# A change to a kernel

A Trainium2 kernel in raw Bass. Each change is traced through the code before it is run; then its result is given, and at the end why.

## The inputs

The reference program's inputs, by name, type and shape:

~~~text
L0_attn_x: float32 [2, 2048, 256]
L0_attn_W_q: float32 [256, 256]
L0_attn_W_k: float32 [256, 256]
L0_attn_W_v: float32 [256, 256]
L0_attn_W_o: float32 [256, 256]
L0_ffn_w_router: float32 [256, 16]
L0_ffn_w_fc: float32 [16, 256, 128]
L0_ffn_w_gate: float32 [16, 256, 128]
L0_ffn_w_proj: float32 [16, 128, 256]
L0_c: float32 [2, 256]
L0_wmod: float32 [256, 1536]
L1_attn_Wq: float32 [256, 256]
L1_attn_Wk: float32 [256, 256]
L1_attn_Wv: float32 [256, 256]
L1_attn_Wo: float32 [256, 256]
L1_ffn_W_qkv: float32 [256, 768]
L1_ffn_b_qkv: float32 [768]
L1_ffn_W_gate: float32 [256, 8]
L1_ffn_b_gate: float32 [8]
L1_ffn_W_experts: float32 [8, 256, 256]
L1_ffn_b_experts: float32 [8, 256]
L1_c: float32 [2, 256]
L1_wmod: float32 [256, 1536]
~~~

## The kernel

This version passes the check below. Parts that the changes do not touch are left out, as marked.

~~~python
from collections import namedtuple
from contextlib import ExitStack
import numpy as np
import concourse.bass as bass
from concourse import mybir
ALU = mybir.AluOpType
ACT = mybir.ActivationFunctionType
AX = mybir.AxisListType
F32 = mybir.dt.float32
BF16 = mybir.dt.bfloat16
F32R = mybir.dt.float32r
I32 = mybir.dt.int32
U32 = mybir.dt.uint32
ds = bass.ds
P = 128
B, T, D = 2, 2048, 256
NH, HD = 16, 16
NT = B * T // P
TPB = T // P
G = 512
TPG = G // P
GPB = T // G
KH = D // P
HG = 4
NHG = NH // HG
AUG = HD + 1
# ... lines 27 to 31 left out
XROWS = SHIFT0 + LOROWS
HROWS = 64
PAIRS = 2
# ... lines 35 to 38 left out
EPS_LN, EPS_LIN = 1e-5, 1e-6
HALF = D // 2
NHH = NH // KH
# ... lines 42 to 63 left out
def load_and_modulate(nc, m, io):
    with ExitStack() as ctx:
        sb, pb, sem = allocators(ctx, nc, "mod")
# ... lines 67 to 74 left out
        rows = pb("mod_rows", [P, 2 * B, 512])
# ... lines 76 to 160 left out
    sb, pb, sem = allocators(ctx, nc, tag)
# ... lines 162 to 189 left out
        for half in range(KH):
# ... lines 191 to 195 left out
def ln_shift(nc, act, m, ln, n, b, layer, which, h_free=lambda: None, slot=0):
    act.wait_ge(ln.zT_ready, n + 1)
    h_free()
    for half in range(KH):
        shift = m.modv[:, layer, 2 * which, half, ds(b, 1)]
        scale = m.modv[:, layer, 2 * which + 1, half, ds(b, 1)]
# ... lines 202 to 204 left out
    sb, pb, sem = allocators(ctx, nc, tag)
# ... lines 206 to 216 left out
def split_store(sync, io, sp, n, b, q, paired):
    for a in range(4):
        sync.wait_ge(sp.lo_ready, n * 4 + a + 1)
        r = a % 2
        for part, (dram, row0) in enumerate((((io.q_hi, 0), (io.q_lo, NSHIFT)), ((io.k_hi, 0), (io.k_lo, 0)))[a // 2]):
            rows = dram[ds(b, 1)].rearrange("a h c t -> (a h) c t")[:, row0:row0 + HD, ds(q * G, G)]
# ... lines 223 to 226 left out
            sync.dma_start(dst, sp.parts[:, a, part].bitcast(F32)).then_inc(sp.stored, 16)
def store_values(sync, io, va, v_copied, v_stored, n, b, q):
    sync.wait_ge(v_copied, n * 2 + 2)
    for g in range(NHG):
        dst = io.v_rows[ds(b, 1), g].rearrange("a p t n -> (a p) t n")[:, ds(q * TPG, TPG)]
        sync.dma_start(dst, va[:, :, g * VROW:(g + 1) * VROW]).then_inc(v_stored, 16)
def project_layer0(nc, m, io):
    with ExitStack() as ctx:
        sb, pb, sem = allocators(ctx, nc, "qkv0")
        ln, sp = ln_buffers(ctx, nc, "qkv0", ring=2), split_buffers(ctx, nc, "qkv0")
        w_qk = sb("w_qk", [P, KH, 4 * P])
        w_v = sb("w_v", [P, KH, D])
        cos, sin = sb("cos", [P, T]), sb("sin", [P, T])
        prod = sb("prod", [P, 4, G])
        va = sb("va", [P, TPG, NH * AUG])
        qk_ps = pb("qk_ps", [P, 4, G])
        v_ps = pb("v_ps", [P, TPG, D])
        loaded, ones_set = sem("loaded"), sem("ones_set")
        qk_ready, v_ready, v_copied, v_stored = sem("qk_ready"), sem("v_ready"), sem("v_copied"), sem("v_stored")
# ... lines 246 to 248 left out
        def _(sync):
            sync.dma_start(w_qk[:], io.l0_wqk).then_inc(loaded, 16)
            sync.dma_start(w_v[:], io.l0_wv).then_inc(loaded, 16)
            sync.dma_start(cos[:], io.cos).then_inc(loaded, 16)
            sync.dma_start(sin[:], io.sin).then_inc(loaded, 16)
# ... lines 254 to 258 left out
            sync.wait_ge(v_stored, B * GPB * 16 * NHG)
            sync.wait_ge(sp.stored, B * GPB * 16 * 4 * NPART)
        @block.gpsimd
        def _(pool):
            nc.gpsimd.memset(va[:].rearrange("p t (h c) -> p (t h) c", c=AUG)[:, :, HD:AUG], 1.0).then_inc(ones_set, 1)
        @block.vector
        def _(dve):
# ... lines 266 to 268 left out
            dve.wait_ge(loaded, 64)
            dve.wait_ge(m.x_loaded[1], 16)
            with dve.Fori(0, B) as b:
                with dve.Fori(0, GPB) as q:
# ... lines 273 to 277 left out
                    for a in range(2):
                        dve.wait_ge(qk_ready, n * 4 + 2 * a + 2)
                        dve.wait_ge(sp.whole_ready, n * 4 + 2 * a)
                        for r, (src, by) in enumerate(((0, c), (1, s), (0, s), (1, c))):
                            nc.vector.tensor_tensor(prod[:, r], qk_ps[:, 2 * a + src], by, ALU.mult).then_inc(prod_ready, 1)
# ... lines 283 to 285 left out
                        nc.vector.tensor_tensor(sp.whole[:, 2 * a + 1], prod[:, 2], prod[:, 3], ALU.add).then_inc(sp.whole_ready, 1)
# ... lines 287 to 289 left out
        def _(act):
# ... lines 291 to 293 left out
            with act.Fori(0, B) as b:
                with act.Fori(0, GPB) as q:
# ... lines 296 to 301 left out
                    act.wait_ge(v_stored, n * (16 * NHG))
                    for pair in range(2):
# ... lines 304 to 306 left out
                        nc.scalar.activation(dst, src, ACT.Copy).then_inc(v_copied, 1)
# ... lines 308 to 310 left out
        def _(pe):
            ln_tensor(nc, pe, m, ln, 0)
            pe.wait_ge(loaded, 64)
            with pe.Fori(0, B * GPB // 2) as i:
                for slot in range(2):
# ... lines 316 to 325 left out
                    pe.wait_ge(v_copied, n * 2)
# ... lines 327 to 341 left out
def softmax_attention(nc, m, io, tag, zero_slots=False):
    with ExitStack() as ctx:
        sb, pb, sem = allocators(ctx, nc, tag)
# ... lines 345 to 358 left out
        o_ps = pb("o_ps", [P, G])
# ... lines 360 to 363 left out
        s_ready, exp_done, pv_done = sem("s_ready"), sem("exp_done"), sem("pv_done")
# ... lines 365 to 367 left out
        o_copied, inv_ready = sem("o_copied"), sem("inv_ready")
# ... lines 369 to 385 left out
        def load_q(eng, it, j):
            for half in range(2):
                row = half * HROWS
                for row0, rows, dram in ((0, HD, q_hi), (HD, HD, q_hi), (SHIFT0, LOROWS, q_lo)):
                    src = dram[ds(it, 1), j // GPB, half].rearrange("a c p t -> (a c) p t")
                    eng.dma_start(q_raw[row + row0:row + row0 + rows, j % QR],
                                  src[:, :, (j % GPB) * G:(j % GPB + 1) * G]).then_inc(q_loaded[j % QR], 16)
        def load_k(eng, it, g):
            for half in range(2):
                row = half * HROWS
                for row0, dram in ((0, k_hi), (HD, k_lo), (SHIFT0 + NSHIFT, k_hi)):
                    src = dram[ds(it, 1), g, half].rearrange("a c p t -> (a c) p t")
                    eng.dma_start(k_raw[row + row0:row + row0 + HD, g % 2], src).then_inc(k_loaded[g % 2], 16)
        def load_v(eng, it, g):
            eng.dma_start(v_sb[:, g % 2], vd[ds(it, 1), g].rearrange("a p t n -> (a p) t n")).then_inc(v_loaded[g % 2], 16)
        def store_shift(eng, n, j):
# ... lines 402 to 404 left out
            for part in range(NSHIFT):
                for half in range(2):
# ... lines 407 to 409 left out
                    eng.dma_start(dst, src[part:part + 1, half]).then_inc(shift_stored, 16)
        @block.sync
        def _(sync):
# ... lines 413 to 430 left out
            for r in range(QR):
                sync.wait_ge(q_loaded[r], NQ * (B * NHG * GPB // QR + (r < 3)))
# ... lines 433 to 437 left out
        def _(pool):
# ... lines 439 to 441 left out
            if zero_slots:
# ... lines 443 to 445 left out
                pool.wait_ge(exp_done, KT * HG)
# ... lines 447 to 451 left out
        def _(pe):
            def maxima(used, r, j, k, it2):
# ... lines 454 to 460 left out
                pair, tile, part = k // (TPG * GPB), k // GPB % TPG, k % GPB
                for half in range(2):
                    rows = slice(half * HROWS, half * HROWS + XROWS)
# ... lines 464 to 469 left out
            def scores(n, j, u, h, first=False):
                c = n * EXPS + u * HG + h
                if u == 0 and h == 0:
                    pe.wait_ge(shift_stored, NSH * (n + 1))
                if j == 0 and u == 0 and h < SB:
                    if not first:
                        pe.wait_ge(exp_done, n * EXPS)
                else:
                    pe.wait_ge(exp_done, c - SB + 1)
                pair, rows = h // 2, slice(h % 2 * HROWS, h % 2 * HROWS + XROWS)
                nc.tensor.matmul(s_ps[:, (j * EXPS + u * HG + h) % SB], k_sb[rows, j // GPB % 2, pair, u * P:(u + 1) * P],
                                 q_sb[rows, j % QR, pair], start=True, stop=True).then_inc(s_ready, 1)
            def values(n, j, u, it):
                pe.wait_ge(exp_done, n * EXPS + (u + 1) * HG)
                if u == 0:
                    pe.wait_ge(o_copied, n)
                    if j % GPB == 0:
                        g = j // GPB
                        pe.wait_ge(v_loaded[g % 2], 16 * (it * (NG // 2) + g // 2 + 1))
                for h in range(HG):
                    last = nc.tensor.matmul(o_ps[32 * h:32 * h + AUG], v_sb[:, j // GPB % 2, u, h * AUG:(h + 1) * AUG],
                                            probs[:, u % 2, h], start=(u == 0), stop=(u == KT - 1))
                last.then_inc(pv_done, 1)
            def turn_result(n, used, r):
                pe.wait_ge(o_copied, n + 1)
# ... lines 495 to 533 left out
        def _(act):
            def exps(n, j, u, h):
                c = n * EXPS + u * HG + h
                act.wait_ge(s_ready, c + 1)
                nc.scalar.activation(probs[:, u % 2, h], s_ps[:, (j * EXPS + u * HG + h) % SB], ACT.Exp,
                                     scale=float(HD) ** -0.5).then_inc(exp_done, 1)
            def copy_result(n, it, j):
                act.wait_ge(pv_done, (n + 1) * KT)
                act.wait_ge(slot_ready, result_ready(it, j))
                nc.scalar.activation(o_sb[:], o_ps[:], ACT.Copy).then_inc(o_copied, 1)
# ... lines 544 to 557 left out
            act.wait_ge(s_ready, NIT * NB * EXPS + SB)
        @block.vector
        def _(dve):
# ... lines 561 to 563 left out
            def row_maxima(n, j, s, taken):
                if s == 0:
                    dve.wait_ge(slot_taken, taken)
                    for half in range(2):
                        parts = part_max[:, j % 2, :, half].rearrange("p (a c) -> p a c", c=GPB)
                        ins = nc.vector.reduce_max(row_max[:, half * PAIRS * TPG:(half + 1) * PAIRS * TPG], parts, AX.X)
                    ins.then_inc(rowmax_step, 1)
# ... lines 571 to 582 left out
            def divide(n, it, j, used, r):
                heads = max_ps[:, r, 0].rearrange("p (t h c) -> p t h c", t=TPG, h=HG)
                dve.wait_ge(slot_ready, used + 1)
                nc.vector.reciprocal(inv[:], heads[:, :, :, HD]).then_inc(inv_ready, 1)
                dve.wait_ge(inv_ready, n + 1)
                dst = att[:, ds(it, 1), j // GPB, (j % GPB) * TPG:(j % GPB + 1) * TPG].rearrange("p a t (h c) -> p (a t) h c", h=HG)
                nc.vector.tensor_tensor(dst, heads[:, :, :, 0:HD], inv[:].unsqueeze(3).broadcast_to([P, TPG, HG, HD]),
                                        ALU.mult).then_inc(slot_taken, 1)
            nc.vector.memset(o_ps[:], 0.0).then_inc(o_zeroed, 1)
# ... lines 592 to 610 left out
    sb, pb, sem = allocators(ctx, nc, tag)
# ... lines 612 to 621 left out
        for half in range(KH):
# ... lines 623 to 628 left out
        for kh in range(KH):
# ... lines 630 to 633 left out
def wo_scalar(nc, act, wo, n):
    act.wait_ge(wo.a_turned, n + 1)
    act.wait_ge(wo.y_ready, n * 2)
    for half in range(KH):
        nc.scalar.activation(wo.aT[:, half], wo.aT_ps[:, half], ACT.Copy).then_inc(wo.aT_copied, 1)
def wo_vector(nc, dve, m, wo, n, b, layer):
    for pair in range(2):
        dve.wait_ge(wo.y_ready, n * 2 + pair + 1)
        gate = m.gates[:, layer, 0, ds(b, 1)].broadcast_to([P, 2, D])
        nc.vector.tensor_tensor(wo.y[:, 2 * pair:2 * pair + 2], wo.y_ps[:, 2 * pair:2 * pair + 2], gate, ALU.mult).then_inc(wo.y_scaled, 1)
    for pair in range(2):
        dve.wait_ge(wo.y_scaled, n * 2 + pair + 1)
        xs = m.x[:, ds(n * TPG + 2 * pair, 2)]
        nc.vector.tensor_tensor(xs, xs, wo.y[:, 2 * pair:2 * pair + 2], ALU.add).then_inc(wo.x_added, 1)
# ... lines 648 to 650 left out
    sb, pb, sem = allocators(ctx, nc, tag)
# ... lines 652 to 659 left out
def route_vector(nc, dve, m, rt, n, logits_ps, bias=None):
    E = rt.E
    done = [0]
    def step(ins):
        ins.then_inc(rt.step, 1)
# ... lines 665 to 699 left out
def finish_attention0_and_route(nc, m, io):
    with ExitStack() as ctx:
        sb, pb, sem = allocators(ctx, nc, "post0")
        ln, wo, rt = ln_buffers(ctx, nc, "post0"), wo_buffers(ctx, nc, "post0"), route_buffers(ctx, nc, "post0", E0)
        w_router = sb("w_router", [P, KH, E0])
        logits_ps = pb("logits_ps", [P, TPG, E0])
        loaded, z_kept, routed = sem("loaded"), sem("z_kept"), sem("routed")
# ... lines 707 to 709 left out
        def _(sync):
            sync.dma_start(wo.w[:], io.l0_wo).then_inc(wo.w_loaded, 16)
            sync.dma_start(w_router[:], io.w_router).then_inc(loaded, 16)
        LAST = B * GPB - 1
        @block.tensor
        def _(pe):
# ... lines 716 to 728 left out
            pe.wait_ge(loaded, 16)
# ... lines 730 to 738 left out
        def _(act):
            def copy_attention(n):
# ... lines 741 to 743 left out
                nc.scalar.activation(wo.a[:].rearrange("p t (g c) -> p g t c", g=NHG), src, ACT.Copy).then_inc(wo.a_ready, 1)
            def shift_and_keep(n):
                ln_shift(nc, act, m, ln, n, n // GPB, 0, 1, lambda: act.wait_ge(rt.logits_ready, n))
                act.wait_ge(ln.z_ready, n * TPG + TPG)
                nc.scalar.activation(m.z_all[:, ds(n * TPG, TPG)], ln.z[:], ACT.Copy).then_inc(z_kept, 1)
# ... lines 749 to 783 left out
def dispatch(nc, m, io):
    with ExitStack() as ctx:
        sb, pb, sem = allocators(ctx, nc, "disp")
        S = 2 * TPB
# ... lines 788 to 790 left out
        before = [sb(f"before{i}", [P, B, S, E0]) for i in range(2)]
# ... lines 792 to 808 left out
        def _(dve):
            n = [0]
            def step_done(*instructions):
                for ins in instructions:
                    ins.then_inc(step, 1)
# ... lines 814 to 841 left out
        def _(pool):
# ... lines 843 to 850 left out
            pool.wait_ge(rows_put, 16 * B * 2 * TPB)
def run_experts(nc, m, io):
    with ExitStack() as ctx:
        sb, pb, sem = allocators(ctx, nc, "moe")
        ET = B * CAP // P
        NSL = B * CAP
        rows = sb("rows", [P, 2, ET, D])
        w_gf = sb("w_gf", [P, 2, KH, 2 * HID])
        w_pr = sb("w_pr", [P, 2, D])
        hT = sb("hT", [P, KH, NSL])
# ... lines 861 to 864 left out
        loaded = [sem(f"loaded{r}") for r in range(2)]
# ... lines 866 to 871 left out
        def _(sync):
            def load(e, r):
                sync.dma_start(rows[:, r], tiles(io.slot_rows)[ds(e, 1)].rearrange("a p t d -> (a p) t d")).then_inc(loaded[r], 16)
                sync.dma_start(w_gf[:, r], io.w_gate_fc[ds(e, 1)].rearrange("a p k n -> (a p) k n")).then_inc(loaded[r], 16)
                sync.dma_start(w_pr[:, r], io.w_proj[ds(e, 1)].rearrange("a p n -> (a p) n")).then_inc(loaded[r], 16)
# ... lines 877 to 892 left out
        def _(pe):
            def turn(e, i, r):
                pe.wait_ge(loaded[r], 48 * (i + 1))
# ... lines 896 to 900 left out
            def expert(i, r, last_one=False):
# ... lines 902 to 904 left out
                for v in range(2):
                    for kh in range(KH):
                        last = nc.tensor.matmul(gf_ps[:, v], w_gf[:, r, kh, v * HID:(v + 1) * HID], hT[:, kh],
# ... lines 908 to 924 left out
        def _(act):
            def shift(e):
                act.wait_ge(turned, e + 1)
                act.wait_ge(gf_ready, e * 2)
                for half in range(KH):
                    for b in range(B):
                        cols = slice(b * CAP, (b + 1) * CAP)
                        nc.scalar.activation(hT[:, half, cols], rT_ps[:, half, cols], ACT.Identity,
                                             bias=m.modv[:, 0, 2, half, b:b + 1],
                                             scale=m.modv[:, 0, 3, half, b:b + 1]).then_inc(h_ready, 1)
# ... lines 935 to 944 left out
        def _(dve):
            with dve.Fori(0, E0 // 2) as i:
                for r in range(2):
# ... lines 948 to 951 left out
                    nc.vector.tensor_tensor(hid[:], act_gate[:], gf_ps[:, 1], ALU.mult).then_inc(hid_ready, 1)
                    dve.wait_ge(stored[r], i * 16)
                    for b in range(B):
                        dve.wait_ge(y_ready, e * 2 + b + 1)
                        gate = m.gates[:, 0, 1, b].unsqueeze(1).broadcast_to([P, 2, D])
                        nc.vector.tensor_tensor(y[:, r, 2 * b:2 * b + 2], y_ps[:, 2 * b:2 * b + 2], gate, ALU.mult).then_inc(y_scaled, 1)
def linear_attention(nc, m, io):
    with ExitStack() as ctx:
        sb, pb, sem = allocators(ctx, nc, "lin")
        ln = ln_buffers(ctx, nc, "lin")
        HV = NHH * AUG
        HW = P // HG
        qk_ps = pb("qk_ps", [P, 4, G])
        kv_ps = pb("kv_ps", [P, 2 * D])
        o_ps = pb("o_ps", [P, NHG, P])
# ... lines 967 to 977 stand in the diff
        kv_state = sb("kv_state", [P, 2, NHH, HW])
        o_sb = sb("o_sb", [P, NHG, P])
        den = sb("den", [P, NH])
        got = sb("got", [P, TPG, 2, D])
        rows_in = [sem(f"rows_in{t}") for t in range(TPG)]
# ... lines 983 to 989 stand in the diff
        st_ready, st_masked, st_added, den_step = sem("st_ready"), sem("st_masked"), sem("st_added"), sem("den_step")
        block = ctx.enter_context(nc.Block())
        TB1 = TPB + 1
# ... lines 993 to 1000 stand in the diff
            nc.gpsimd.memset(va[:].rearrange("p r (h c) -> p (r h) c", c=AUG)[:, :, HD:AUG], 1.0).then_inc(ones_set, 1)
            for tile in range(NT):
                t = tile % TPG
                if t == 0 and tile > 0:
                    pool.wait_ge(row_added, 2 * tile)
                for k in range(2):
                    nc.gpsimd.indirect_dma_start(
                        out=got[:, t, k], out_offset=None, in_=io.slot_out,
                        in_offset=bass.IndirectOffsetOnAxis(ap=m.get_at[:, tile // TPB, k, tile % TPB:tile % TPB + 1], axis=0),
                        bounds_check=SLOTS - 1, oob_is_err=False).then_inc(rows_in[t], 16)
        Q_HALVES, K_HALVES = (0, 1), (2, 3)
        @block.tensor
# ... lines 1013 to 1024 stand in the diff
                for g in range(NHG):
                    last = nc.tensor.transpose(turn_ps[:, g], o_sb[:, g], m.ident[:])
                last.then_inc(o_turned, 1)
            def project(halves):
                for a in halves:
                    for kh in range(KH):
                        last = nc.tensor.matmul(qk_ps[:, a], w_qk[:, kh, a * P:(a + 1) * P], ln.hT[:, kh],
# ... lines 1032 to 1038 stand in the diff
            with pe.Fori(0, B) as b:
                with pe.Fori(0, GPB) as q:
                    n = group_of(b, q)
# ... lines 1042 to 1084 stand in the diff
                        if half == 0:
                            pe.wait_ge(st_added, b * TB1 + q * TPG + TPG + 1)
                        else:
                            pe.wait_ge(wo.a_ready, (n + 1) * TPG)
                        for t in range(TPG):
                            last = nc.tensor.transpose(ln.zT[:, half, t * P:(t + 1) * P], ln.z[:, t, half * P:(half + 1) * P], m.ident[:])
                    last.then_inc(ln.zT_ready, 1)
                    wo_turn(nc, pe, m, wo, n, n * TPG + TPG)
                    pe.wait_ge(ln.h_ready, (n + 2) * KH)
                    project(K_HALVES)
# ... lines 1095 to 1140 stand in the diff
                        dve.wait_ge(rows_in[t], 32 * (n + 1))
                    else:
                        dve.wait_ge(row_added, n * 2 * TPG + t + 1)
                    x = m.x[:, ds(tile + t, 1)].rearrange("p a d -> p (a d)")
                    p = m.top_p[:, ds(b, 1), k, ds(tile % TPB + t, 1)].rearrange("p a t -> p (a t)")
                    nc.vector.scalar_tensor_tensor(x, got[:, t, k], p, x, ALU.mult, ALU.add).then_inc(row_added, 1)
            def relu(halves, n, first):
                for i, a in enumerate(halves):
                    dve.wait_ge(qk_ready, n * 4 + first + i + 1)
                    nc.vector.tensor_scalar(qkT[:, a], qk_ps[:, a], 0.0, EPS_LIN, ALU.max, ALU.add).then_inc(qk_copied, 1)
            def divide(n, t):
                c = n * TPG + t
                heads = turn_ps.rearrange("p g (h c) -> p (g h) c", c=HW)
                dve.wait_ge(o_turned, c + 1)
                nc.vector.tensor_scalar(den[:], heads[:, :, HD], EPS_LIN, None, ALU.add).then_inc(den_step, 1)
                dve.wait_ge(den_step, c * 2 + 1)
                nc.vector.reciprocal(den[:], den[:]).then_inc(den_step, 1)
                dve.wait_ge(den_step, c * 2 + 2)
                if t == 0:
                    dve.wait_ge(wo.a_turned, n)
                nc.vector.tensor_tensor(wo.a[:, t].rearrange("p (h c) -> p h c", c=HD), heads[:, :, 0:HD],
                                        den[:].unsqueeze(2).broadcast_to([P, NH, HD]), ALU.mult).then_inc(wo.a_ready, 1)
            def group(b, q, last_one=False):
                n = group_of(b, q)
# ... lines 1165 to 1192 stand in the diff
                        divide(n, t - 1)
                    if t < 2 and not last_one:
                        add_rows(n + 1, b_next, tile, t)
                    if t == 2:
                        if not last_one:
                            dve.wait_ge(row_added, (n + 2) * 2 * TPG)
                        ln_stats(nc, dve, m, ln, n + 1, tile)
                divide(n, TPG - 1)
                relu(K_HALVES, n + 1, 0)
                wo_vector(nc, dve, m, wo, n, b, 1)
            for k in range(2):
                add_rows(0, 0, 0, k)
# ... lines 1205 to 1211 stand in the diff
                    dve.wait_ge(o_ready, b * TPB)
                nc.vector.memset(kv_state[:], 0.0).then_inc(st_added, 1)
                with dve.Fori(0, GPB - (b == B - 1)) as q:
                    group(b, q)
            group(B - 1, GPB - 1, last_one=True)
def project_layer1_ffn(nc, m, io):
    with ExitStack() as ctx:
        sb, pb, sem = allocators(ctx, nc, "ffn1")
        ln, sp, rt = ln_buffers(ctx, nc, "ffn1", ring=2), split_buffers(ctx, nc, "ffn1"), route_buffers(ctx, nc, "ffn1", E1)
# ... lines 1221 to 1223 left out
        va = sb("va", [P, TPG, NH * AUG])
# ... lines 1225 to 1229 left out
        qk_ps = pb("qk_ps", [P, 4, G])
# ... lines 1231 to 1233 left out
        loaded, ones_set = sem("loaded"), sem("ones_set")
        qk_ready, v_ready, v_copied, v_stored = sem("qk_ready"), sem("v_ready"), sem("v_copied"), sem("v_stored")
# ... lines 1236 to 1240 left out
        def _(sync):
            for dst, src in ((w_qkv, io.w_qkv), (b_qk, io.b_qk), (b_v, io.b_v), (w_gate, io.w_gate1), (b_gate, io.b_gate1),
                             (w_exp, io.w_exp), (b_exp, io.b_exp)):
                sync.dma_start(dst[:], src).then_inc(loaded, 16)
            with sync.Fori(0, B) as b:
                with sync.Fori(0, GPB) as q:
                    n = group_of(b, q)
                    store_values(sync, io, va, v_copied, v_stored, n, b, q)
                    split_store(sync, io, sp, n, b, q, paired=False)
            sync.wait_ge(v_stored, B * GPB * 16 * NHG)
            sync.wait_ge(sp.stored, B * GPB * 16 * 4 * NPART)
        @block.gpsimd
        def _(pool):
            nc.gpsimd.memset(va[:].rearrange("p t (h c) -> p (t h) c", c=AUG)[:, :, HD:AUG], 1.0).then_inc(ones_set, 1)
        @block.tensor
        def _(pe):
            ln_tensor(nc, pe, m, ln, 0)
            pe.wait_ge(loaded, 7 * 16)
            with pe.Fori(0, B * GPB // 2) as i:
                for slot in range(2):
                    n = 2 * i + slot
                    hT = ln.hT[:, slot * KH:(slot + 1) * KH]
                    pe.wait_ge(ln.h_ready, n * KH + KH)
                    for t in range(TPG):
                        for kh in range(KH):
                            last = nc.tensor.matmul(logits_ps[:, t], hT[:, kh, t * P:(t + 1) * P], w_gate[:, kh],
# ... lines 1267 to 1285 left out
                    pe.wait_ge(v_copied, n * 2 + 2)
# ... lines 1287 to 1303 left out
        def _(act):
            act.wait_ge(loaded, 7 * 16)
# ... lines 1306 to 1308 left out
            with act.Fori(0, B) as b:
                with act.Fori(0, GPB) as q:
# ... lines 1311 to 1314 left out
                    for a in range(4):
                        act.wait_ge(qk_ready, n * 4 + a + 1)
                        nc.scalar.activation(sp.whole[:, a], qk_ps[:, a], ACT.Identity, bias=b_qk[:, a:a + 1]).then_inc(sp.whole_ready, 1)
# ... lines 1318 to 1321 left out
                    nc.scalar.activation(combT[:], combT_ps, ACT.Copy).then_inc(combT_copied, 1)
# ... lines 1323 to 1325 left out
        def _(dve):
            ln_stats(nc, dve, m, ln, 0, 0)
            ln_normalize(nc, dve, m, ln, 0, 0, lambda: None)
            dve.wait_ge(loaded, 7 * 16)
            dve.wait_ge(ones_set, 1)
            with dve.Fori(0, B) as b:
                with dve.Fori(0, GPB) as q:
# ... lines 1333 to 1335 left out
                    for k in range(2):
                        nc.vector.tensor_tensor(shares[:, k], rt.hot[:, k],
                                                rt.top[:, :, k:k + 1].broadcast_to([P, TPG, E1]), ALU.mult).then_inc(share_ready, 1)
                    dve.wait_ge(share_ready, n * 2 + 2)
                    nc.vector.tensor_tensor(comb[:], shares[:, 0], shares[:, 1], ALU.add).then_inc(comb_ready, 1)
                    dve.wait_ge(v_stored, n * (16 * NHG))
                    for pair in range(2):
                        dve.wait_ge(v_ready, n * 2 + pair + 1)
                        for t in (2 * pair, 2 * pair + 1):
                            ins = nc.vector.tensor_tensor(va[:, t].rearrange("p (h c) -> p h c", c=AUG)[:, :, 0:HD],
                                                          v_ps[:, t].rearrange("p (h c) -> p h c", c=HD),
                                                          b_v[:].rearrange("p (h c) -> p h c", c=HD), ALU.add)
                        ins.then_inc(v_copied, 1)
# ... lines 1349 to 1352 left out
                    for t in range(TPG):
# ... lines 1354 to 1359 left out
                        for e in range(E1):
# ... lines 1361 to 1363 left out
                            nc.vector.scalar_tensor_tensor(acc[:, t], qk_ps[:, e // 2, (e % 2) * D:(e % 2 + 1) * D], comb[:, t, e:e + 1],
                                                           acc[:, t], ALU.mult, ALU.add).then_inc(acc_step, 1)
                    dve.wait_ge(acc_step, (n + 1) * TPG * NACC)
                    gate = m.gates[:, 1, 1, ds(b, 1)].broadcast_to([P, TPG, D])
                    nc.vector.tensor_tensor(acc_g[:], acc[:], gate, ALU.mult).then_inc(gated, 1)
                    dve.wait_ge(gated, n + 1)
                    xs = m.x[:, ds(n * TPG, TPG)]
                    nc.vector.tensor_tensor(xs, xs, acc_g[:], ALU.add).then_inc(x_added, 1)
                    dve.wait_ge(x_added, n + 1)
def add_attention_and_store(nc, m, io):
    with ExitStack() as ctx:
        sb, pb, sem = allocators(ctx, nc, "end")
# ... lines 1376 to 1380 left out
        def _(dve):
            for n in range(B * GPB):
# ... lines 1383 to 1386 left out
                for t in range(TPG):
                    ins = nc.vector.tensor_tensor(scaled[:, n % 2, t].rearrange("p (g c) -> p g c", g=NHG), src[:, t],
                                                  m.gates[:, 1, 1, b].rearrange("p (g c) -> p g c", g=NHG), ALU.mult)
                ins.then_inc(y_scaled, 1)
                dve.wait_ge(y_scaled, n + 1)
                xs = m.x[:, n * TPG:(n + 1) * TPG]
                nc.vector.tensor_tensor(xs, xs, scaled[:, n % 2], ALU.add).then_inc(y_added, 1)
# ... lines 1394 to 1401 left out
def declare_state(nc, ctx):
    sb, _, sem = allocators(ctx, nc, "all")
# ... lines 1404 to 1407 left out
    m.ident, m.ident_b = sb("ident", [P, P]), sb("ident_b", [P, P], BF16)
    m.triu, m.triu_b = sb("triu", [P, P]), sb("triu_b", [P, P], BF16)
# ... lines 1410 to 1412 left out
    m.top_p, m.top_e = sb("top_p", [P, B, 2, TPB]), sb("top_e", [P, B, 2, TPB])
    m.get_at = sb("get_at", [P, B, 2, TPB], I32)
    m.chosen = sb("chosen", [P, B, 2, TPB, E0], BF16)
    return m
def build_program(nc, tensors, out):
    dram = lambda name, shape, dt=F32: nc.dram_tensor(name, shape, dt).ap()
    io = named(out=out, **tensors,
               q_hi=dram("q_hi", [B, NH, HD, T]), q_lo=dram("q_lo", [B, NH, LOROWS, T]),
               k_hi=dram("k_hi", [B, NH, HD, T]), k_lo=dram("k_lo", [B, NH, HD, T]),
               shift=dram("shift", [P, CUTS]),
               v_rows=dram("v_rows", [B, NHG, P, TPB, VROW]),
               slot_rows=dram("slot_rows", [SLOTS, D]), slot_out=dram("slot_out", [SLOTS, D]))
    with ExitStack() as ctx:
# ... lines 1426 to 1428 left out
        with nc.sbuf_tensor("z_all", [P, NT, D], F32) as z_all:
            m.z_all = z_all
            with nc.sbuf_tensor("att0", [P, B, NHG, TPB, HG * HD], F32) as att:
# ... lines 1432 to 1437 left out
        with nc.sbuf_tensor("att1", [P, B, NHG, TPB, HG * HD], F32) as att:
# ... lines 1439 to 1441 left out
def host_layout(inputs):
    f = lambda name: np.ascontiguousarray(inputs[name])
    halves = lambda w: np.ascontiguousarray(w.reshape(KH, P, -1).transpose(1, 0, 2))
    pairs = lambda w: w.reshape(NH, HD // 2, 2, D).transpose(2, 0, 1, 3).reshape(D, D)
    pos = np.arange(T, dtype=np.float32)[None, :]
    freq = np.exp(np.float32(-np.log(10000.0)) * np.arange(0, HD, 2, dtype=np.float32) / np.float32(HD)).astype(np.float32)
    angle = np.tile(freq, NH)[:, None] * pos
    pi = np.arange(P)
    out = {
        "x": f("L0_attn_x").reshape(B * T, D),
        "c_t": np.stack([f("L0_c").T.reshape(KH, P, B), f("L1_c").T.reshape(KH, P, B)]).transpose(2, 0, 1, 3),
        "wmod": np.stack([halves(f("L0_wmod")), halves(f("L1_wmod"))], axis=1),
        "l0_wqk": halves(np.concatenate([pairs(f("L0_attn_W_q")), pairs(f("L0_attn_W_k"))]).T),
        "l0_wv": halves(f("L0_attn_W_v").T),
        "l0_wo": halves(f("L0_attn_W_o").T),
        "w_router": halves(f("L0_ffn_w_router")),
        "w_gate_fc": np.concatenate([f("L0_ffn_w_gate").reshape(E0, KH, P, HID), f("L0_ffn_w_fc").reshape(E0, KH, P, HID)],
# ... lines 1459 to 1465 stand in the diff
        "b_v": np.broadcast_to(f("L1_ffn_b_qkv")[2 * D:], (P, D)),
        "w_gate1": halves(f("L1_ffn_W_gate")),
        "b_gate1": np.broadcast_to(f("L1_ffn_b_gate"), (P, E1)),
        "w_exp": halves(f("L1_ffn_W_experts").transpose(1, 0, 2).reshape(D, E1 * D)),
        "b_exp": f("L1_ffn_b_experts"),
# ... lines 1471 to 1476 stand in the diff
    }
    return {k: np.ascontiguousarray(v) for k, v in out.items()}
def kernel(**inputs):
    import concourse.bacc as _bacc
    from concourse.bass_utils import run_bass_kernel_spmd as _run
    nc = _bacc.Bacc("TRN2", target_bir_lowering=False, num_devices=1)
    arrays = host_layout({k: np.asarray(v) for k, v in inputs.items()})
    tensors = {name: nc.dram_tensor(f"in_{name}", a.shape, mybir.dt.from_np(a.dtype), kind="ExternalInput").ap()
               for name, a in arrays.items()}
    build_program(nc, tensors, nc.dram_tensor("out", [B * T, D], F32, kind="ExternalOutput").ap())
    r = _run(nc, [{f"in_{k}": v for k, v in arrays.items()}], core_ids=[0])
    return r.results[0]["out"].reshape(B, T, D)
~~~

## The check

Each version is built for the chip and then run in the instruction-level simulator with its race detector on. The run must end, and the outputs must be finite and agree with the reference within bounds. A version can fail by a data race, a semaphore race, a deadlock, NaN or inf, wrong values, a read of memory that it has not written, or a refusal by the build. The simulator fills memory that was never written with NaN and refuses most reads of bytes that still belong to an earlier tile. The race detector takes semaphore waits and drains, with what follows from them, as order. Queue order serves between TensorE's matmuls and transposes, except in the row-tile case below; on another engine it does not order a compute instruction's write after an earlier compute instruction's read, whatever the distance. It also counts as data races, when nothing orders them, two engines on one PSUM bank and 32-partition quadrant, reads included; two matmuls from different row tiles of one tiling mode into one bank and quadrant; and two Pool instructions in which different Q7 cores both read or both write the same 16 partitions, the cores being counted from each operand's start partition. A wait on an engine's compute instruction covers its earlier compute instructions. Most reads of SBUF or PSUM bytes last written under another tensor's name are refused, padding included.

## Change 1, to the kernel above

~~~diff
--- before.py
+++ after.py
@@ -967,11 +967,11 @@
         st_ps = ln.zT[:, 0, 0:NH * AUG]
         turn_ps = ln.zT[:, 1].rearrange("p (g n) -> p g n", n=P)
         wo = wo_buffers(ctx, nc, "lin", qk_ps[:, 0:2], ln.zT[:].rearrange("p a n -> p (a n)").rearrange("p (t d) -> p t d", d=D))
-        w_qk, w_kv = sb("w_qk", [P, KH, 2 * D]), sb("w_kv", [P, KH, 2 * D])
-        head_of = sb("head_of", [P, NHH])
+        w_qk, w_v = sb("w_qk", [P, KH, 2 * D]), sb("w_v", [P, KH, D])
+        head_of, parity = sb("head_of", [P, NHH]), sb("parity", [P, 2])
         qkT = sb("qkT", [P, 4, G])
-        q_wide = sb("q_wide", [P, 2, 2, NHH, P])
-        masked = sb("masked", [P, 2, NHH, P])
+        q_one = sb("q_one", [P, 2, 2, G])
+        masked = sb("masked", [P, 2, HG, 4, P])
         k_tok = sb("k_tok", [P, 2, D])
         va = sb("va", [P, 2, NH * AUG])
         kv_new = sb("kv_new", [P, 2, HV])
@@ -983,7 +983,7 @@
         row_added = sem("row_added")
         loaded, ones_set = sem("loaded"), sem("ones_set")
         qk_ready, qk_copied = sem("qk_ready"), sem("qk_copied")
-        wide_ready = (sem("wide_ready0"), sem("wide_ready1"))
+        one_ready, state_read = sem("one_ready"), sem("state_read")
         kv_ready, k_copied, v_copied = sem("kv_ready"), sem("k_copied"), sem("v_copied")
         o_copied, o_turned = sem("o_copied"), sem("o_turned")
         s_ready, masked_ready, o_ready = sem("s_ready"), sem("masked_ready"), sem("o_ready")
@@ -993,8 +993,9 @@
         @block.sync
         def _(sync):
             sync.dma_start(w_qk[:], io.l1_wqk).then_inc(loaded, 16)
-            sync.dma_start(w_kv[:], io.l1_wkv).then_inc(loaded, 16)
+            sync.dma_start(w_v[:], io.l1_wv).then_inc(loaded, 16)
             sync.dma_start(head_of[:], io.head_of).then_inc(loaded, 16)
+            sync.dma_start(parity[:], io.parity).then_inc(loaded, 16)
             sync.dma_start(wo.w[:], io.l1_wo).then_inc(loaded, 16)
         @block.gpsimd
         def _(pool):
@@ -1013,12 +1014,38 @@
         def _(pe):
             def tokens_kv(n, t):
                 c = n * TPG + t
+                tok = slice(t * P, (t + 1) * P)
                 pe.wait_ge(k_copied, c)
                 pe.wait_ge(v_copied, c)
                 for kh in range(KH):
-                    last = nc.tensor.matmul(kv_ps[:], ln.hT[:, kh, t * P:(t + 1) * P], w_kv[:, kh],
-                                            start=(kh == 0), stop=(kh == KH - 1))
+                    nc.tensor.matmul(kv_ps[:, 0:D], ln.hT[:, kh, tok], w_v[:, kh], start=(kh == 0), stop=(kh == KH - 1))
+                if t == 0:
+                    pe.wait_ge(qk_copied, n * 4 + 2)
+                for half in range(2):
+                    last = nc.tensor.transpose(kv_ps[:, D + half * P:D + (half + 1) * P], qkT[:, 2 + half, tok], m.ident[:])
                 last.then_inc(kv_ready, 1)
+            def scores(n, t):
+                tok = slice(t * P, (t + 1) * P)
+                if t == 0:
+                    pe.wait_ge(qk_copied, n * 4 + 4)
+                    pe.wait_ge(one_ready, n * 2 + 2)
+                else:
+                    pe.wait_ge(masked_ready, (n * TPG + t) * 2)
+                for half in range(2):
+                    for r in range(HG):
+                        rows = slice(32 * r, 32 * r + 32)
+                        last = nc.tensor.matmul(qk_ps[:, r, half * 2 * P:(half + 1) * 2 * P], qkT[rows, 2 + half, tok],
+                                                q_one[rows, half, :, tok], start=True, stop=True, skip_group_check=True)
+                last.then_inc(s_ready, 1)
+            def values(c, t, part):
+                pe.wait_ge(masked_ready, c * 2 + part + 1)
+                for g in (part, 2 + part):
+                    for h in range(HG):
+                        hh = g * HG + h
+                        last = nc.tensor.matmul(o_ps[HW * h:HW * h + AUG, g], va[:, t % 2, hh * AUG:(hh + 1) * AUG],
+                                                masked[:, t % 2, 2 * part + h // 2, g // 2 * 2 + h % 2], start=False, stop=True,
+                                                skip_group_check=True)
+                return last
             def turn_sums(c):
                 pe.wait_ge(o_copied, c + 1)
                 pe.wait_ge(wo.a_ready, c)
@@ -1032,7 +1059,7 @@
                                                 start=(kh == 0), stop=(kh == KH - 1))
                     last.then_inc(qk_ready, 1)
             ln_tensor(nc, pe, m, ln, 0)
-            pe.wait_ge(loaded, 64)
+            pe.wait_ge(loaded, 80)
             pe.wait_ge(ones_set, 1)
             pe.wait_ge(ln.h_ready, KH)
             project(K_HALVES)
@@ -1042,43 +1069,34 @@
                     pe.wait_ge(wo.aT_copied, n * KH)
                     project(Q_HALVES)
                     tokens_kv(n, 0)
+                    scores(n, 0)
                     for t in range(TPG):
                         c = n * TPG + t
                         tok = slice(t * P, (t + 1) * P)
-                        if t == 0:
-                            pe.wait_ge(qk_copied, n * 4 + 4)
-                        for half in range(2):
-                            pe.wait_ge(wide_ready[half], c + 1)
-                            for g in range(2):
-                                last = nc.tensor.matmul(qk_ps[:, 2 * half + g], qkT[:, 2 + half, tok],
-                                                        q_wide[:, t % 2, half, g * HG:(g + 1) * HG].rearrange("p h n -> p (h n)"),
-                                                        start=True, stop=True)
-                            last.then_inc(s_ready, 1)
                         if t + 1 < TPG:
                             tokens_kv(n, t + 1)
-                        if t > 0:
-                            turn_sums(c - 1)
-                        pe.wait_ge(o_copied, c)
-                        pe.wait_ge(st_added, b * TB1 + q * TPG + t + 1)
+                        pe.wait_ge(k_copied, c + 1)
                         pe.wait_ge(v_copied, c + 1)
-                        for g in range(NHG):
-                            half, h0 = g // 2, g % 2 * HG
-                            nc.tensor.matmul(o_ps[:, g], kv_state[:, half, h0:h0 + HG].rearrange("p h c -> p (h c)"),
-                                             qkT[:, half, tok], start=True, stop=False, skip_group_check=True)
-                            if g % 2 == 0:
-                                pe.wait_ge(masked_ready, c * 2 + half + 1)
-                            for h in range(HG):
-                                hh = g * HG + h
-                                last = nc.tensor.matmul(o_ps[HW * h:HW * h + AUG, g], va[:, t % 2, hh * AUG:(hh + 1) * AUG],
-                                                        masked[:, half, h0 + h], start=False, stop=True, skip_group_check=True)
-                        last.then_inc(o_ready, 1)
-                        pe.wait_ge(k_copied, c + 1)
+                        pe.wait_ge(st_masked, c)
                         if t == 0:
                             pe.wait_ge(wo.y_scaled, n * 2)
                         for half in range(2):
                             last = nc.tensor.matmul(st_ps[:, half * HV:(half + 1) * HV], k_tok[:, t % 2, half * HALF:(half + 1) * HALF],
                                                     va[:, t % 2, half * HV:(half + 1) * HV], start=True, stop=True)
                         last.then_inc(st_ready, 1)
+                        if t > 0:
+                            turn_sums(c - 1)
+                        pe.wait_ge(o_copied, c)
+                        pe.wait_ge(st_added, b * TB1 + q * TPG + t + 1)
+                        for g in range(NHG):
+                            half, h0 = g // 2, g % 2 * HG
+                            last = nc.tensor.matmul(o_ps[:, g], kv_state[:, half, h0:h0 + HG].rearrange("p h c -> p (h c)"),
+                                                    qkT[:, half, tok], start=(g == 0), stop=False, skip_group_check=True)
+                        last.then_inc(state_read, 1)
+                        values(c, t, 0)
+                        if t + 1 < TPG:
+                            scores(n, t + 1)
+                        values(c, t, 1).then_inc(o_ready, 1)
                     turn_sums(n * TPG + TPG - 1)
                     pe.wait_ge(ln.z_ready, (n + 2) * TPG)
                     for half in range(KH):
@@ -1095,46 +1113,39 @@
                     wo_project(nc, pe, wo, n)
         @block.scalar
         def _(act):
-            def widen(t):
-                for h in range(NHH):
-                    ins = nc.scalar.activation(q_wide[:, t % 2, 1, h], qkT[:, 1, t * P:(t + 1) * P], ACT.Copy, scale=head_of[:, h:h + 1])
-                ins.then_inc(wide_ready[1], 1)
+            def part_heads(n):
+                for half in range(2):
+                    act.wait_ge(qk_copied, n * 4 + 3 + half)
+                    for one in range(2):
+                        ins = nc.scalar.activation(q_one[:, half, one], qkT[:, half], ACT.Copy, scale=parity[:, one:one + 1])
+                    ins.then_inc(one_ready, 1)
             def copy_sums(c):
                 act.wait_ge(o_ready, c + 1)
                 act.wait_ge(o_turned, c)
                 nc.scalar.activation(o_sb[:], o_ps[:], ACT.Copy).then_inc(o_copied, 1)
             act.wait_ge(ones_set, 1)
-            act.wait_ge(loaded, 64)
+            act.wait_ge(loaded, 80)
             ln_root(nc, act, m, ln, 0)
             ln_shift(nc, act, m, ln, 0, 0, 1, 0)
             with act.Fori(0, B) as b:
                 with act.Fori(0, GPB) as q:
                     n = group_of(b, q)
                     b_next, _ = next_group(b, q)
-                    act.wait_ge(qk_copied, n * 4 + 4)
-                    widen(0)
+                    part_heads(n)
                     for t in range(TPG):
                         c = n * TPG + t
                         act.wait_ge(kv_ready, c + 1)
                         nc.scalar.activation(va[:, t % 2].rearrange("p (h c) -> p h c", c=AUG)[:, :, 0:HD],
-                                             kv_ps[:, D:2 * D].rearrange("p (h c) -> p h c", c=HD), ACT.Copy).then_inc(v_copied, 1)
+                                             kv_ps[:, 0:D].rearrange("p (h c) -> p h c", c=HD), ACT.Copy).then_inc(v_copied, 1)
+                        nc.scalar.activation(k_tok[:, t % 2], kv_ps[:, D:2 * D], ACT.Copy).then_inc(k_copied, 1)
                         if t > 0:
                             copy_sums(c - 1)
-                        if t + 1 < TPG:
-                            widen(t + 1)
                     ln_root(nc, act, m, ln, n + 1)
                     copy_sums(n * TPG + TPG - 1)
                     ln_shift(nc, act, m, ln, n + 1, b_next, 1, 0)
                     wo_scalar(nc, act, wo, n)
         @block.vector
         def _(dve):
-            def widen(t):
-                nc.vector.tensor_tensor(q_wide[:, t % 2, 0],
-                                        qkT[:, 0, t * P:(t + 1) * P].unsqueeze(1).broadcast_to([P, NHH, P]),
-                                        head_of[:].unsqueeze(2).broadcast_to([P, NHH, P]), ALU.mult).then_inc(wide_ready[0], 1)
-            def tokens_k(n, t):
-                dve.wait_ge(v_copied, n * TPG + t + 1)
-                nc.vector.tensor_scalar(k_tok[:, t % 2], kv_ps[:, 0:D], 0.0, EPS_LIN, ALU.max, ALU.add).then_inc(k_copied, 1)
             def add_rows(n, b, tile, k):
                 for t in range(TPG):
                     if k == 0:
@@ -1165,28 +1176,24 @@
                 b_next, tile = next_group(b, q)
                 dve.wait_ge(o_ready, n * TPG)
                 relu(Q_HALVES, n, 2)
-                dve.wait_ge(qk_copied, n * 4 + 3)
-                widen(0)
-                tokens_k(n, 0)
                 for t in range(TPG):
                     c = n * TPG + t
-                    for half in range(2):
-                        dve.wait_ge(s_ready, c * 2 + half + 1)
-                        nc.vector.tensor_tensor(masked[:, half],
-                                                qk_ps[:, 2 * half:2 * half + 2].rearrange("p g (h n) -> p (g h) n", n=P),
+                    dve.wait_ge(s_ready, c + 1)
+                    for part in range(2):
+                        banks = slice(2 * part, 2 * part + 2)
+                        nc.vector.tensor_tensor(masked[:, t % 2, banks].rearrange("p r e n -> p (r e) n"),
+                                                qk_ps[:, banks].rearrange("p r (e n) -> p (r e) n", n=P),
                                                 m.triu[:].unsqueeze(1).broadcast_to([P, NHH, P]), ALU.mult).then_inc(masked_ready, 1)
-                    if t + 1 < TPG:
-                        widen(t + 1)
-                        tokens_k(n, t + 1)
                     if t == TPG - 1:
                         ln_normalize(nc, dve, m, ln, n + 1, tile, lambda: None)
                     dve.wait_ge(st_ready, c + 1)
+                    dve.wait_ge(st_added, b * (TPB + 1) + q * TPG + t + 1)
                     nc.vector.tensor_tensor(kv_new[:].rearrange("p a (h c) -> p a h c", c=AUG),
                                             st_ps.rearrange("p (a h c) -> p a h c", a=2, c=AUG),
                                             head_of[:].unsqueeze(1).unsqueeze(3).broadcast_to([P, 2, NHH, AUG]),
                                             ALU.mult).then_inc(st_masked, 1)
                     dve.wait_ge(st_masked, c + 1)
-                    dve.wait_ge(o_ready, c + 1)
+                    dve.wait_ge(state_read, c + 1)
                     state = kv_state[:, :, :, 0:AUG]
                     nc.vector.tensor_tensor(state, state, kv_new[:].rearrange("p a (h c) -> p a h c", c=AUG), ALU.add).then_inc(st_added, 1)
                     if t > 0:
@@ -1205,7 +1212,7 @@
             dve.wait_ge(row_added, 2 * TPG)
             ln_stats(nc, dve, m, ln, 0, 0)
             ln_normalize(nc, dve, m, ln, 0, 0, lambda: None)
-            dve.wait_ge(loaded, 64)
+            dve.wait_ge(loaded, 80)
             relu(K_HALVES, 0, 0)
             for b in range(B):
                 if b:
@@ -1459,7 +1466,7 @@
                                     axis=3).transpose(0, 2, 1, 3),
         "w_proj": f("L0_ffn_w_proj"),
         "l1_wqk": halves(np.concatenate([f("L1_attn_Wq"), f("L1_attn_Wk")]).T),
-        "l1_wkv": halves(np.concatenate([f("L1_attn_Wk"), f("L1_attn_Wv")]).T),
+        "l1_wv": halves(f("L1_attn_Wv").T),
         "l1_wo": halves(f("L1_attn_Wo").T),
         "w_qkv": halves(f("L1_ffn_W_qkv")),
         "b_qk": f("L1_ffn_b_qkv")[:2 * D].reshape(4, P).T,
@@ -1471,6 +1478,7 @@
         "ident": np.eye(P, dtype=np.float32),
         "triu": (pi[:, None] <= pi[None, :]).astype(np.float32),
         "iota": np.tile(np.arange(E0, dtype=np.float32), (P, 1)),
+        "parity": (pi[:, None] // HD % 2 == np.arange(2)[None, :]).astype(np.float32),
         "head_of": (pi[:, None] // HD == np.arange(NHH)[None, :]).astype(np.float32),
         "cos": np.cos(angle).astype(np.float32),
         "sin": np.sin(angle).astype(np.float32),
~~~

### Trace

1. Diff by hunk.
   - Buffers: `w_kv` becomes `w_v`; `parity` [P,2] is new; `q_wide` becomes `q_one` [P,2,2,512]; `masked` grows to [P,2,4,4,128].
   - Semaphores: `wide_ready` pair goes; `one_ready`, `state_read` come.
   - Loads: `io.l1_wv` and `io.parity`, five DMAs on `loaded`, waits 64 to 80.
   - PE: `tokens_kv` writes V to `kv_ps[:, 0:D]` and transposes K into `kv_ps[:, D:]`; new `scores` (32-row tiles, `qk_ps` banks 0 to 3) and `values`; the `st_ps` product moves ahead of the state product; `start=(g == 0)`.
   - ACT: `part_heads` replaces `widen`; ACT now writes `k_tok` too.
   - DVE: `widen` and `tokens_k` go; masks are made per pair of banks; waits on `st_added` and `state_read`.
   - Host: `l1_wv`, `parity`.

2. Loads and space. The DMAs are w_qk, w_v, head_of, parity, wo.w: 5 × 16 = 80, and PE, ACT and DVE all wait for the full 80, so no partial count is used. Per partition: `q_wide` 16384 B to `q_one` 8192; `masked` 8192 to 16384; `w_kv` 4096 to `w_v` 2048; `parity` adds 8. The total shrinks.

3. Do the row tiles of `scores` share a bank? `qk_ps[:, r, half * 2 * P:...]` has 512 fp32 per index, one 2 KiB bank. Row tile r writes only bank r, in both halves (columns 0:256, then 256:512). The Trainium skill's PSUM page makes two row tiles in one bank the hazard; bank 0 sees only row tile 0. The second half's `start=True` clears bits, not data, and nothing accumulates there. `last` is r=3 of half 1; the TensorE page says matmuls complete in program order, so `s_ready` covers all eight.

4. Operand shapes in `scores`. lhsT `qkT[rows, 2 + half, tok]` is [32,128]; rhs `q_one[rows, half, :, tok]` is [32,2,128], 256 elements with unit inner step; the output is [128,256]. Starts 0, 32, 64, 96 are row-tile positions. The counts agree, though the output has one free dim and the rhs two; the Trainium skill does not say that these must match in rank.

5. Are the heads indexed right? In a half, partitions 32r..32r+31 hold heads 2r and 2r+1; `parity` (pi//16 % 2) keeps one. So bank r, column block half·2+one, is head half·8+2r+one. DVE keeps that as `masked[:, t % 2, r, e]`. `values` takes hh = 4g+h from `2 * part + h // 2, g // 2 * 2 + h % 2`. For g=3, h=2: part 1, r=3, e=2; head 8+6+0 = 14 = 4·3+2. For g=0, h=1: r=0, e=1, head 1. Part 0 uses r 0 and 1 (g 0, 2), and the DVE's part 0 writes banks 0:2, so `masked_ready` at c·2+part+1 is the right one.

6. Written bits in `o_ps`. [P,4,128] is one bank. At g=0 `start=True` clears the bank over all four quadrants; g=1..3 overwrite where bits are clear. All state products precede `values`, which then adds. Had every g kept `start=True` the result would still hold, as all of them come before `values`; either way no partial sum is lost. Partitions 17..31 of each quadrant get zeros from the memset of `kv_state`.

7. `tokens_kv`. The V group is closed (kh=1) before the transposes touch the same bank; cleared bits leave its data. K readiness: `relu(K_HALVES, 0, 0)` gives `qk_copied` 1, 2, and each group adds Q at 4n+3, 4n+4 and the next K at 4n+5, 4n+6. The wait `n * 4 + 2` is exact. The values in `qkT` already carry max and EPS_LIN, so `k_tok` equals the old one. Bank reuse: the next call waits `k_copied` and `v_copied` at c, so ACT has finished both reads.

8. `va` and `k_tok` slots. ACT writes slot t%2 after `kv_ready` c+1. That increment for t=2 comes from iteration 1, after iteration 0's `values` and state sum. For t=1, issued in iteration 0, the last slot 1 reader is tile 3 of the earlier group, before it on PE. The PE reads wait `k_copied` and `v_copied` c+1.

9. `q_one` and `qkT`. ACT writes `q_one` after `qk_copied` 4n+3+half. Could PE still read the earlier group's? `relu(Q_HALVES)` follows `dve.wait_ge(o_ready, n * TPG)`, which covers every PE read of group n-1. PE reads after `one_ready` n·2+2. The K rows of `qkT` are rewritten only after `qk_ready` from `project(K_HALVES)`, later than all transposes and scores.

10. `masked` and `qk_ps` reuse. `scores(n, t+1)` waits `masked_ready` (c+1)·2, so both DVE reads of tile t are over. DVE writes slot (t+1)%2 after `s_ready` c+2, which follows `values(c-1, t-1, 1)` in PE order: the old reader of that slot is done. Group end: `project(K_HALVES)` and `wo_turn` write those banks after PE has waited for the last `masked_ready`.

11. `st_ps` moved early. Tile c waits `st_masked` c, one increment per tile, so DVE has read the previous sum. At t=0 the `wo.y_scaled` n·2 wait still guards the `y_ps` overlay on `zT`. ACT's read of `zT` in `ln_shift` ended before `h_ready`, on which `project` waited. `turn_ps` is the other bank, guarded by `a_ready`.

12. `kv_new` and `kv_state`. With st products earlier, can `kv_new` be overwritten before its add has read it? The wait `b * (TPB + 1) + q * TPG + t + 1` counts the memset plus all earlier adds: at b=1, q=0, t=0 it is 18 = 17+1, memset included. That closes the write after read and the read of the state. The add waits `state_read` c+1, so PE has finished reading. Across batches the memset waits `o_ready` b·TPB; the prior add is ordered by PE's `st_added` wait before `zT`, then `y_ready` in `wo_vector`.

13. Deadlock, tile t=1. PE: tokens(2) needs ACT's copies of tile 1, posted by tokens(1) in iteration 0. The st product needs `st_masked` of tile 0; DVE reaches that with `st_ready` from iteration 0. `turn_sums(0)` needs `o_copied`, from ACT after k_tok(1) and `o_ready` of tile 0. State needs the add of tile 0, which needs `state_read` of tile 0, already posted. Masks of tile 1 need `scores(1)`, issued in iteration 0 after masks of tile 0. DVE `divide(0)` needs `o_turned`, issued before any wait on it. At t=3 `ln_normalize` needs ACT's `ln_root`, past k_tok(3) and copy_sums(2), whose `o_ready` comes from iteration 2. At t=0 `scores` needs `part_heads`, which needs only relu Q. No cycle appears.

14. Removed waits. DVE's `o_ready` c+1 inside the loop guarded `kv_state`, now under `state_read`; the `wide_ready` waits went with their buffer. No remaining line reads `q_wide`, `w_kv` or `l1_wkv`.

15. Weighing. No fault was found. The riskiest new access is the row-tiled score product into four `qk_ps` banks; `qk_ps[:, r, ...]` closes bank sharing and `pe.wait_ge(masked_ready, (n * TPG + t) * 2)` closes reuse. Some doubt stays over the two-dimensional moving operand. The forecast is a pass.

Verdict before the run: it passes the check (chance of passing: 84 in 100).

### Result

The version passed the check. It also gave the right result on a Trainium2 chip.

## Why change 1 passed

A near version failed with a data race:

~~~text
PsumBankConflict: PSUM bank conflict (core 0): DVE READ(lin_qk_ps) and the earlier PE WRITE(lin_qk_ps) both use PSUM bank 2, partitions 0-31, and nothing orders them: the earlier instruction is PE instruction #7160 and engine DVE is only synchronized with PE instructions through #7159.
Prior Instruction I-19065 :  PE Matmult out=[dt.float32@lin_qk_ps_set+256:[[2048, 128], [1, 256]]] in=[dt.float32@lin_q_one_set+1024:[[2048, 32], [512, 2], [1, 128]], dt.float32@lin_qkT_set+1536:[[2048, 32], [1, 128]]] start_tensor_calc=True stop_tensor_calc=True tile_size=(32, 128) tile_position=(0, 0) 
[cut]
~~~

From that version to this one (the hunks that bear on the fault; one other is left out):

~~~diff
--- before.py
+++ after.py
@@ -1037,12 +1037,13 @@
                         last = nc.tensor.matmul(qk_ps[:, r, half * 2 * P:(half + 1) * 2 * P], qkT[rows, 2 + half, tok],
                                                 q_one[rows, half, :, tok], start=True, stop=True, skip_group_check=True)
-                    last.then_inc(s_ready, 1)
-            def values(c, t, half):
-                pe.wait_ge(masked_ready, c * 2 + half + 1)
-                for g in (2 * half, 2 * half + 1):
+                last.then_inc(s_ready, 1)
+            def values(c, t, part):
+                pe.wait_ge(masked_ready, c * 2 + part + 1)
+                for g in (part, 2 + part):
                     for h in range(HG):
                         hh = g * HG + h
                         last = nc.tensor.matmul(o_ps[HW * h:HW * h + AUG, g], va[:, t % 2, hh * AUG:(hh + 1) * AUG],
-                                                masked[:, t % 2, half, g % 2 * HG + h], start=False, stop=True, skip_group_check=True)
+                                                masked[:, t % 2, 2 * part + h // 2, g // 2 * 2 + h % 2], start=False, stop=True,
+                                                skip_group_check=True)
                 return last
             def turn_sums(c):
@@ -1091,5 +1092,5 @@
                             half, h0 = g // 2, g % 2 * HG
                             last = nc.tensor.matmul(o_ps[:, g], kv_state[:, half, h0:h0 + HG].rearrange("p h c -> p (h c)"),
-                                                    qkT[:, half, tok], start=True, stop=False, skip_group_check=True)
+                                                    qkT[:, half, tok], start=(g == 0), stop=False, skip_group_check=True)
                         last.then_inc(state_read, 1)
                         values(c, t, 0)
@@ -1178,13 +1179,14 @@
                 for t in range(TPG):
                     c = n * TPG + t
-                    for half in range(2):
-                        dve.wait_ge(s_ready, c * 2 + half + 1)
-                        nc.vector.tensor_tensor(masked[:, t % 2, half].rearrange("p (r e) n -> p r e n", e=2),
-                                                qk_ps[:, :, half * 2 * P:(half + 1) * 2 * P].rearrange("p r (e n) -> p r e n", n=P),
-                                                m.triu[:].unsqueeze(1).unsqueeze(1).broadcast_to([P, HG, 2, P]),
-                                                ALU.mult).then_inc(masked_ready, 1)
+                    dve.wait_ge(s_ready, c + 1)
+                    for part in range(2):
+                        banks = slice(2 * part, 2 * part + 2)
+                        nc.vector.tensor_tensor(masked[:, t % 2, banks].rearrange("p r e n -> p (r e) n"),
+                                                qk_ps[:, banks].rearrange("p r (e n) -> p (r e) n", n=P),
+                                                m.triu[:].unsqueeze(1).broadcast_to([P, NHH, P]), ALU.mult).then_inc(masked_ready, 1)
                     if t == TPG - 1:
                         ln_normalize(nc, dve, m, ln, n + 1, tile, lambda: None)
                     dve.wait_ge(st_ready, c + 1)
+                    dve.wait_ge(st_added, b * (TPB + 1) + q * TPG + t + 1)
                     nc.vector.tensor_tensor(kv_new[:].rearrange("p a (h c) -> p a h c", c=AUG),
                                             st_ps.rearrange("p (a h c) -> p a h c", a=2, c=AUG),
~~~

The easiest place to break is the handover of the score banks from PE to DVE. `scores` puts row group r in `qk_ps[:, r, ...]`, and both values of `half` write into that same bank, at columns 0:256 and 256:512. A signal after one half would let DVE read a bank that PE is still writing.

The near version did that: `last.then_inc(s_ready, 1)` stood inside the `half` loop. DVE waited for `c * 2 + half + 1`, then read `qk_ps[:, :, half * 2 * P:(half + 1) * 2 * P]`, all four banks. The message names a DVE read and PE instruction #7160, with DVE synchronized only through #7159. The printed matmul writes at `+256` with `tile_position=(0, 0)`: r=0 of half 1. #7159 is likely r=3 of half 0.

Here the increment stands after both loops and DVE does `dve.wait_ge(s_ready, c + 1)`. The next overwrite waits for `masked_ready` at `(n * TPG + t) * 2`, so both mask reads are over.

The deciding rule, two engines on one bank and quadrant, comes from the check and the message. The Trainium skill's PSUM page says the same, disjoint columns included. In the kernel before the change, each half had its own banks, `2 * half + g`, so a signal per half was safe there.

The trace in hindsight. The forecast was right. Step 3 decided it by noting that `s_ready` "covers all eight" matmuls, with step 10 closing the reuse. It asked only about two row tiles, not about DVE reading a bank during half 1.

Step 6 is false: "Had every g kept `start=True` the result would still hold". Each start clears the bits of the whole bank, so after g=3 the bits of g=0, 1 and 2 are clear. The first `start=False` write of `values` there overwrites the state product. `start=(g == 0)` is therefore needed; that case was not run in isolation.

The result settles step 4's doubt about the two-dimensional moving operand. Step 11's ordering of `ln_shift` rests partly on left-out lines.

To carry over. When matmuls are regrouped so that successive passes share PSUM banks, check that the semaphore the reader waits on follows the last write into each bank it reads, whichever columns it takes. When accumulations are reordered, check that no later start in the bank clears the bits of a sum still open.
